# A change to a kernel

A Trainium2 kernel in Tile. Each change is traced through the code before it is run; then its result is given, and at the end why.

## The inputs

From the reference program:

~~~python
kernel_name = 'mk_seq_postln_d1_jaxref_r4_4c2e28'
~~~

The reference program's inputs, by name, type and shape:

~~~text
L0_attn_X: float32 [4, 2048, 256]
L0_attn_Wq: float32 [256, 256]
L0_attn_bq: float32 [256]
L0_attn_Wk: float32 [256, 256]
L0_attn_bk: float32 [256]
L0_attn_Wv: float32 [256, 256]
L0_attn_bv: float32 [256]
L0_ffn_router_w: float32 [256, 16]
L0_ffn_router_bias: float32 [16]
L0_ffn_expert_gate_w: float32 [15, 256, 128]
L0_ffn_expert_up_w: float32 [15, 256, 128]
L0_ffn_expert_down_w: float32 [15, 128, 256]
L0_ffn_conv_w: float32 [128, 256, 3]
L0_ffn_shared_up_w: float32 [256, 128]
L0_ffn_shared_down_w: float32 [128, 256]
~~~

## The kernel

This version passes the check below. Parts that the changes do not touch are left out, as marked.

~~~python
from contextlib import ExitStack
import concourse.bass as bass
import concourse.tile as tile
from concourse import mybir
from concourse.bass import ds
from concourse.masks import make_identity
from concourse._compat import with_exitstack
F32 = mybir.dt.float32
I32 = mybir.dt.int32
U32 = mybir.dt.uint32
AF = mybir.ActivationFunctionType
ALU = mybir.AluOpType
AX = mybir.AxisListType
PSUM = bass.MemoryType.PSUM
DRAM = bass.MemoryType.DRAM
P = 128
B, L, D = 4, 2048, 256
H, HD = 16, 16
BLK = 32
NB = L // BLK
NSEL = 256
NT = B * L
E, NI = 16, 128
TB = 512
# ... lines 25 to 31 left out
def constants(nc, pool):
    c = {}
    ident = pool.tile([P, P], F32, tag="ident", name="ident")
# ... lines 35 to 79 left out
        for row, value in pairs:
# ... lines 81 to 91 left out
    pick = pool.tile([P, P], F32, tag="pick", name="pick")
    turn = pool.tile([P, P], F32, tag="turn", name="turn")
    for a in range(2):
        half = slice(64 * a, 64 * a + 64)
# ... lines 96 to 113 left out
    c.update(ident=ident, perm=perm, j64=j64, base=base, modd=modd, meven=meven, iota=iota, eps=eps)
    return c
def project_any(tc, c, x, weights, tables, sums):
    nc = tc.nc
    ident = c["ident"]
    with ExitStack() as st:
        wp = st.enter_context(tc.tile_pool(name="a_w", bufs=1))
        p2 = st.enter_context(tc.tile_pool(name="a_2", bufs=3))
        p6 = st.enter_context(tc.tile_pool(name="a_6", bufs=6))
        ps_t = st.enter_context(tc.tile_pool(name="a_pt", bufs=3, space=PSUM))
        ps_p = st.enter_context(tc.tile_pool(name="a_pp", bufs=4, space=PSUM))
        wT, bs = [], []
        for i, (w, b) in enumerate(weights):
# ... lines 127 to 130 left out
            pt = ps_t.tile([P, 2, D], F32, tag="pt", name=f"ptw{i}")
# ... lines 132 to 140 left out
        for ch in range(NCHUNK):
# ... lines 142 to 146 left out
            for kc in range(2):
                pt = ps_t.tile([P, TB], F32, tag="pt", name=f"pt{ch}_{kc}")
# ... lines 149 to 179 left out
def select_any(tc, c, sums, nd, keep):
    nc = tc.nc
    ident, iota = c["ident"], c["iota"]
    qsum, ksum, vsum = sums
    with ExitStack() as st:
        p1 = st.enter_context(tc.tile_pool(name="b_1", bufs=1))
        p2 = st.enter_context(tc.tile_pool(name="b_2", bufs=2))
# ... lines 187 to 189 left out
        for half in range(2):
# ... lines 191 to 243 left out
        at = p1.tile([P, NSEL], U32, tag="at", name="at")
# ... lines 245 to 269 left out
        first = edge[:, 0:NSEL]
# ... lines 271 to 285 left out
        nc.vector.tensor_copy(keep["rows"], codeT[:, 0:2, :, :])
# ... lines 287 to 299 left out
        for par in range(2):
            half = slice(par * 64, par * 64 + 64)
# ... lines 302 to 328 left out
        for g4 in range(8):
# ... lines 330 to 334 left out
            lt = p2.tile([NB, 512], F32, tag="lt", name=f"lt{g4}")
            nc.scalar.copy(lt, pl[0:NB, :])
            for i in range(4):
                n = 4 * g4 + i
                cc, oc, b = n // 8, (n // 4) % 2, n % 4
# ... lines 340 to 349 left out
def attend_any(tc, c, tables, keep, att):
# ... lines 351 to 354 left out
    with ExitStack() as st:
        pg = st.enter_context(tc.tile_pool(name="c_g", bufs=3))
        p1 = st.enter_context(tc.tile_pool(name="c_1", bufs=1))
        p2 = st.enter_context(tc.tile_pool(name="c_2", bufs=2))
        ps_ = st.enter_context(tc.tile_pool(name="c_s", bufs=5))
        psS = st.enter_context(tc.tile_pool(name="c_ps", bufs=1, space=PSUM))
# ... lines 361 to 369 left out
        def scores(g, tp, s):
# ... lines 371 to 397 left out
            pS = psS.tile([P, 4, 512], F32, tag="pS", name=f"pS{g}_{tp}")
# ... lines 399 to 419 left out
            s["tiles"].append((sb, vt))
        def maxima(g, s):
# ... lines 422 to 431 left out
            mt = p2.tile([P, 8, 33], F32, tag="mt", name=f"mt{g}")
# ... lines 433 to 436 left out
        def values(g, tp, s):
            sb, vt = s["tiles"][tp]
            nc.vector.tensor_tensor(
                sb, sb, bcast(s["m"][:, 64 * tp : 64 * tp + 64], 32), op=ALU.subtract
            )
            for u in range(2):
                t = 2 * tp + u
                pr = sb[:, 32 * u : 32 * u + 32, :]
                nc.scalar.activation(pr, pr, AF.Exp, scale=0.25)
                pT = p2.tile([P, 32, 32], F32, tag="pT", name=f"pT{g}_{t}")
                nc.vector.transpose(
                    pT.rearrange("p s q -> p (s q)"), pr.rearrange("p s k -> p (s k)")
                )
                v = vbd[u]
                for j in range(4):
                    rows = slice(32 * j, 32 * j + 32)
                    nc.gpsimd.tensor_copy(v[rows, :, j, 0:HD], vt[rows, u])
                pO = psO.tile([P, 2, 512], F32, tag="pO", name=f"pO{g}_{t}")
                for n in range(32):
                    x, y = n % 4, n // 4
                    nc.tensor.matmul(
                        pO[32 * x : 32 * x + 32, y // 4, (y % 4) * 68 : (y % 4) * 68 + 68],
                        lhsT=pT[:, n, :],
                        rhs=v[:, n].rearrange("p j d -> p (j d)"),
                        start=True,
                        stop=True,
                    )
                ob = p2.tile([P, 32, 17], F32, tag="ob", name=f"ob{g}_{t}")
                nc.scalar.copy(
                    ob.rearrange("p (a n) d -> p a (n d)", a=2), pO[:, :, 0:272]
                )
                nc.vector.transpose(s["o"][:, t], ob.rearrange("p n d -> p d n"))
        def combine(g, s):
# ... lines 470 to 488 left out
            mx = p2.tile([P, 2, 33], F32, tag="mx", name=f"mx{g}")
# ... lines 490 to 554 left out
        last = None
        for g in range(17):
            s = {"tiles": []}
# ... lines 558 to 568 left out
            last = s
NBAND = 3 * NB - 2
NOFF = NSEL - NBAND
OT = (4 * NOFF + 31) // 32
# ... lines 573 to 575 left out
KROWS, KFULL = 21, 22
def project(tc, c, pool, x, weights, dram, xsum):
    nc = tc.nc
    ident = c["ident"]
    out = {}
    with ExitStack() as st:
        wp = st.enter_context(tc.tile_pool(name="a_w", bufs=1))
        p2 = st.enter_context(tc.tile_pool(name="a_2", bufs=3))
        p6 = st.enter_context(tc.tile_pool(name="a_6", bufs=6))
        ps_t = st.enter_context(tc.tile_pool(name="a_pt", bufs=2, space=PSUM))
# ... lines 586 to 588 left out
        for i, (w, b) in enumerate(weights):
            wn = wp.tile([P, 2, D], F32, tag=f"wn{i}", name=f"wn{i}")
            nc.scalar.dma_start(out=wn, in_=w.rearrange("(o p) f -> p o f", p=P))
            pt = ps_t.tile([P, 2, D], F32, tag="pt", name=f"ptw{i}")
            for kc in range(2):
                for oc in range(2):
                    nc.tensor.transpose(
                        pt[:, kc, oc * P : (oc + 1) * P], wn[:, oc, kc * P : (kc + 1) * P], ident
                    )
            wt = pool.tile([P, 2, D], F32, tag=f"wt{i}", name=f"wt{i}")
            nc.vector.tensor_copy(wt, pt)
            wT.append(wt)
            bt = pool.tile([P, 2], F32, tag=f"bt{i}", name=f"bt{i}")
            nc.scalar.dma_start(out=bt, in_=b.rearrange("(o p) -> p o", p=P))
            bs.append(bt)
# ... lines 604 to 606 left out
        for i in range(3):
            vt = wp.tile([P, 4, H, 17], F32, tag=f"vt{i}", name=f"vt{i}")
            nc.gpsimd.memset(vt[:, :, :, 16:17], 1.0)
            vts.append(vt)
        for ch in range(NCHUNK):
# ... lines 612 to 615 left out
            for kc in range(2):
                pt = ps_t.tile([P, TB], F32, tag="pt", name=f"pt{ch}_{kc}")
                for j in range(4):
                    nc.tensor.transpose(
                        pt[:, j * P : (j + 1) * P], xt[:, j, kc * P : (kc + 1) * P], ident
                    )
                nc.scalar.copy(xT[:, kc, :], pt)
# ... lines 623 to 629 left out
            for i, (whole, tab) in enumerate((("qT", "tabq"), ("kT", "tabk"), (None, "tabv"))):
                for oc in range(2):
# ... lines 632 to 644 left out
                    else:
                        vb.append(pj)
# ... lines 647 to 654 left out
            for half in range(2):
                pv = ps_v.tile([P, 2, D], F32, tag="pv", name=f"pv{ch}_{half}")
                for jj in range(2):
                    j = 2 * half + jj
                    for oc in range(2):
                        nc.tensor.transpose(
                            pv[:, jj, oc * P : (oc + 1) * P], vb[oc][:, j * P : (j + 1) * P], ident
                        )
                nc.vector.tensor_copy(
                    vt[:, 2 * half : 2 * half + 2, :, 0:HD],
# ... lines 665 to 672 left out
def select(tc, c, wts, xsum, nd, dram, keep):
    nc = tc.nc
    ident = c["ident"]
    with ExitStack() as st:
        p1 = st.enter_context(tc.tile_pool(name="b_1", bufs=1))
        p2 = st.enter_context(tc.tile_pool(name="b_2", bufs=2))
        pst = st.enter_context(tc.tile_pool(name="b_ps", bufs=1, space=PSUM))
        psl = st.enter_context(tc.tile_pool(name="b_pl", bufs=2, space=PSUM))
        sums = []
        for i in range(2):
# ... lines 683 to 700 left out
            sums.append(sm)
        qsum, ksum = sums
        vh = p1.tile([NB, B, D], F32, tag="vh", name="vh")
        for half in range(2):
            pv = psl.tile([P, 512], F32, tag="pl", name=f"pvh{half}")
            for bb in range(2):
                b = 2 * half + bb
# ... lines 708 to 715 left out
            nc.vector.scalar_tensor_tensor(
                vh[:, 2 * half : 2 * half + 2, :],
# ... lines 718 to 724 left out
        for half in range(2):
            nc.gpsimd.iota(
                dist[half * 64 : half * 64 + 64, :], pattern=[[-1, NB]], base=0,
# ... lines 728 to 737 left out
        for par, m in enumerate((c["meven"], c["modd"])):
            q = p1.tile([P, 2, B * NB], F32, tag=f"qpar{par}", name=f"qpar{par}")
            nc.vector.tensor_scalar(q, qsum, m, None, op0=ALU.mult)
            qpar.append(q)
        low_ps = pst.tile([P, 4, 512], F32, tag="low", name="low_ps")
        low4 = low_ps.rearrange("p c (o b k) -> p c o b k", o=2, b=B)
        for par in range(2):
            for oc in range(2):
                for b in range(B):
                    for cc in range(4):
                        rows = slice(32 * cc, 32 * cc + 32)
                        nc.tensor.matmul(
                            low4[par * 64 : par * 64 + 64, cc, oc, b, :],
# ... lines 751 to 763 left out
        off = p1.tile([P, 32, NB], F32, tag="off", name="off")
        nc.vector.tensor_tensor(off, norm, rep(pen, 32), op=ALU.min)
        ndv = nd.rearrange("(b o c e) (q k) -> b o e q c k", b=B, o=2, c=4, k=NB)
        nview = off.rearrange("p (c o b) k -> p c o b k", c=4, o=2)
# ... lines 768 to 791 left out
        at = p1.tile([P, R8], U32, tag="at", name="at")
        for i in range(ROUNDS):
            e = slice(8 * i, 8 * i + 8)
            nc.vector.max(out=vals[:, 0, e], in_=lst)
            nc.vector.max_index(at[:, e], vals[:, 0, e], lst)
# ... lines 797 to 799 left out
        nc.vector.tensor_copy(pos[:, 0, :], at)
# ... lines 801 to 840 left out
        NS = OT * 32
# ... lines 842 to 871 left out
        first = edge[:, 0:NS]
        nc.vector.tensor_scalar(keep["pen"][:, 0, :], first, -BIG, None, op0=ALU.mult)
# ... lines 874 to 885 left out
        nc.vector.scalar_tensor_tensor(
            code[:, 3, :], hq, 1.0, first, op0=ALU.add, op1=ALU.mult
        )
        nc.vector.tensor_scalar(code[:, 3, :], code[:, 3, :], -1.0, None, op0=ALU.add)
        codeT = p1.tile([P, 4, OT, 32], F32, tag="codeT", name="codeT")
# ... lines 891 to 893 left out
        coded = p1.tile([P, 4, OT, B], F32, tag="coded", name="coded")
        for i in range(4):
            for n in range(4):
                k0 = (n - OT * i) % 4
                t0, m = (OT * i + k0) // 4, (OT - k0 + 3) // 4
# ... lines 899 to 901 left out
        nc.vector.tensor_copy(keep["rows"][:, 0:2], coded[:, 0:2])
        nc.vector.tensor_copy(keep["code"], coded[:, 2:4])
        pc = psl.tile([P, 512], F32, tag="pl", name="pc")
        nc.tensor.matmul(
            pc[:, 0 : OT * B], lhsT=c["turn"],
            rhs=coded[:, 1].rearrange("p t b -> p (t b)"), start=True, stop=True,
        )
        nc.vector.tensor_copy(
            keep["rows"][:, 2], pc[:, 0 : OT * B].rearrange("p (t b) -> p t b", b=B)
        )
        pth = psl.tile([P, 512], F32, tag="pl", name="pth")
        nc.tensor.transpose(pth[:, 0:P], thr1.to_broadcast([P, P]), ident)
        thr = p1.tile([P, 2, 2, 2, B], F32, tag="thr", name="thr")
        for par in range(2):
            half = slice(par * 64, par * 64 + 64)
            v = pth[half, 0:P].rearrange("p (j e b o l) -> p j e b o l", j=2, e=2, b=8, o=2)
            for lo in range(2):
                nc.vector.tensor_copy(
                    thr[half, lo], v[:, :, par, 0:B, :, lo].rearrange("p j b o -> p j o b")
# ... lines 921 to 934 left out
        for g4 in range(8):
            pl = psl.tile([P, 512], F32, tag="pl", name=f"pl{g4}")
            for i in range(4):
                nc.tensor.transpose(
                    pl[0:NB, i * P : (i + 1) * P], lowe[:, 4 * g4 + i, :], ident
                )
            lt = p2.tile([NB, 512], F32, tag="lt", name=f"lt{g4}")
            nc.scalar.copy(lt, pl[0:NB, :])
            for i in range(4):
                n = 4 * g4 + i
                cc, oc, b = n // 8, (n // 4) % 2, n % 4
                for par in range(2):
                    f = oc * P + (cc * 2 + par) * HD
# ... lines 948 to 956 left out
        for b in range(B):
            for o in range(2):
                for par in range(2):
                    for cc in range(4):
                        eng = nc.sync if par == 0 else nc.scalar
                        dst = dram["low"][b, 2 * o + cc // 2, :, :, 2 * (cc % 2) + par, :]
                        eng.dma_start(
                            out=dst.rearrange("c w x -> w c x"),
                            in_=lv[par * 64 : par * 64 + 64, b, cc, o],
                        )
# ... lines 967 to 972 stand in the diff
    GALL = 4 * B
    with ExitStack() as st:
        p1 = st.enter_context(tc.tile_pool(name="c_1", bufs=1))
        p2 = st.enter_context(tc.tile_pool(name="c_2", bufs=2))
        p3 = st.enter_context(tc.tile_pool(name="c_3", bufs=3))
        dp = st.enter_context(tc.tile_pool(name="c_d", bufs=1, space=DRAM))
        ps4 = st.enter_context(tc.tile_pool(name="c_p4", bufs=1, space=PSUM))
        ps2 = st.enter_context(tc.tile_pool(name="c_p2", bufs=1, space=PSUM))
        ps1 = st.enter_context(tc.tile_pool(name="c_p1", bufs=1, space=PSUM))
        NQ = 3
        qts, kts = [], []
        for i in range(NQ):
            qts.append(p1.tile([P, L], F32, tag=f"qt{i}", name=f"qt{i}"))
            kts.append(p1.tile([P, L + 64], F32, tag=f"kt{i}", name=f"kt{i}"))
# ... lines 987 to 1009 left out
        for i in range(NO):
# ... lines 1011 to 1014 left out
            qos.append(q)
            kbd.append(k)
        vbd = p1.tile([P, 32, 4, 17], F32, tag="vbd", name="vbd")
# ... lines 1018 to 1023 stand in the diff
            s = {"q": qts[g % NQ], "k": kts[g % NQ]}
            for j in range(4):
                f = ds(64 * i + HD * j, HD)
                nc.sync.dma_start(
                    out=s["q"][32 * j : 32 * j + HD, :], in_=dram["qT"][f, b * L : (b + 1) * L]
                )
                nc.sync.dma_start(
# ... lines 1031 to 1037 stand in the diff
            b, i = g // 4, g % 4
            src = dram["v"][b * L : (b + 1) * L, 68 * i : 68 * i + 68]
            inner = src[32 : 32 + 64 * (NG - 1), :].rearrange("(g p) f -> p g f", p=64)
            h = NG // 2
            parts = []
            for n in range(2):
# ... lines 1044 to 1055 left out
                parts.append(v)
            groups[g]["v"] = parts
        def row_max(g, u):
            s = groups[g]
            pa = ps4.tile([P, 4, 512], F32, tag="pa", name=f"pm{g}_{u}")
            for w in range(2):
                for n in range(4):
                    for j in range(4):
# ... lines 1064 to 1094 stand in the diff
            pa = ps4.tile([P, 4, 512], F32, tag="pa", name=f"ps{g}_{u}")
            for gg in range(4):
# ... lines 1097 to 1132 stand in the diff
                return
            b, t = k // OT, k % OT
            n = k % NO
            gt = p1.tile([P, 2, 512], F32, tag="gt", name=f"gt{k}")
            gv = p1.tile([P, 512], F32, tag="gv", name=f"gv{k}")
            scr = dp.tile([P, 2, 512], F32, tag=f"scr{k % 4}", name=f"scr{k}")
            for i in range(3):
                nc.gpsimd.indirect_dma_start(
                    out=gt[:, i, :] if i < 2 else gv,
                    out_offset=None,
                    in_=rows_of[i],
                    in_offset=bass.IndirectOffsetOnAxis(
                        ap=keep["rows"][:, i, t, b : b + 1], axis=0
                    ),
                )
            nc.sync.dma_start(out=scr, in_=gt)
            for j in range(4):
                for i in range(2):
                    src = scr[32 * j : 32 * j + 32, i, :].rearrange("s (d q) -> d s q", q=32)
                    rows = slice(32 * j, 32 * j + HD)
                    nc.sync.dma_start(
                        out=qos[n][rows] if i == 0 else kbd[n][rows, :, j % 2, :], in_=src
                    )
            tiles[k] = {"n": n, "gv": gv}
        def parts_of(t, i):
            own = [n for n in range(4) if (4 * t + n) // OT == i]
            a, z = own[0], own[-1] + 1
# ... lines 1160 to 1180 stand in the diff
            )
            e = p1.tile([P, 32, 32], F32, tag="eo", name=f"eo{k}")
            nc.vector.tensor_tensor(
                e, pa.rearrange("p a y e k -> p (a y e) k"), bcast(r2, 32), op=ALU.subtract
            )
            nc.scalar.activation(e, e, AF.Exp, scale=0.25)
            eT = p2.tile([P, 32, 32], F32, tag="eT", name=f"eT{k}")
            nc.vector.transpose(
                eT.rearrange("p n q -> p (n q)"), e.rearrange("p n k -> p (n k)")
            )
            d["e"] = eT
            vt = p1.tile([P, 32, HD], F32, tag="vt", name=f"vt{k}")
            nc.vector.transpose(
                vt.rearrange("p s d -> p d s"), d["gv"].rearrange("p (d k) -> p d k", k=32)
            )
            for xx in range(4):
                rows = slice(32 * xx, 32 * xx + 32)
                nc.gpsimd.tensor_copy(vbd[rows, :, xx, 0:HD], vt[rows])
# ... lines 1199 to 1231 stand in the diff
            NS = OT * 32
            rows = slice(32 * i, 32 * i + 32)
            r = lists[b][rows]
            pen = p1.tile([P, 2, NS], F32, tag="penb", name=f"pen{g}")
            for e in range(2):
                nc.vector.stream_shuffle(pen[rows, e, :], keep["pen"][rows, e, :], [b] * 32)
            m = p1.tile([P, 2, NS], F32, tag="mo", name=f"mo{g}")
            nc.vector.tensor_tensor_scan(
                m[rows, 0, :], pen[rows, 0, :], r, -BIG, ALU.add, ALU.max
            )
            nc.vector.tensor_tensor_scan(
                m[rows, 0, ::-1], pen[rows, 1, ::-1], m[rows, 0, ::-1], -BIG, ALU.add, ALU.max
            )
            nc.vector.tensor_tensor(m[rows, 1, :], r, m[rows, 0, :], op=ALU.subtract)
            nc.scalar.activation(m[rows, 1, :], m[rows, 1, :], AF.Exp, scale=0.25)
            ts = range(OT * i // 4, (OT * i + OT - 1) // 4 + 1)
            pt = ps1.tile([P, 512], F32, tag="pt", name=f"pw{g}")
            mT = p1.tile([P, 3, 2, 32], F32, tag="moT", name=f"moT{g}")
            s["mx"] = mT
            p4 = pt[:, 0:192].rearrange("p (t u q) -> p t u q", t=3, u=2)
            for k, t in enumerate(ts):
# ... lines 1253 to 1274 stand in the diff
                )
                hot = p1.tile([P, 2, 3, 256], F32, tag="hot", name=f"hot{g}")
                for u in range(2):
                    nc.vector.tensor_tensor(
                        hot[:, u], rep(c["byq"], 3), bcast(code[:, u], 256), op=ALU.is_equal
                    )
# ... lines 1281 to 1297 stand in the diff
            )
            if part == 2:
                s.pop("hot")
                none = p2.tile([P, 64], F32, tag="none", name=f"none{g}")
                nm = s["off"][:, 16].rearrange("p j w -> p (j w)")
                mx = s["off"][:, 17].rearrange("p j w -> p (j w)")
                nc.vector.tensor_scalar(none, nm, 0.5, -1e9, op0=ALU.is_lt, op1=ALU.mult)
                nc.vector.scalar_tensor_tensor(
                    mx, mx, 0.25, none, op0=ALU.mult, op1=ALU.add
                )
        def merge(g):
            b, i = g // 4, g % 4
            s = groups.pop(g)
            lt = p1.tile([P, 16, 4, 18], F32, tag="lt", name=f"lt{g}")
            for cc in range(4):
                nc.sync.dma_start(
                    out=lt[32 * cc : 32 * cc + 32].rearrange("p w j x -> p (w j x)"),
                    in_=dram["low"][b, i, cc].rearrange("w j x -> (w j x)").unsqueeze(0)
                    .to_broadcast([32, 16 * 4 * 18]),
                )
            ob = s["ob"]
            ot = s["off"].rearrange("p d j w -> p w j d")
            w = p2.tile([P, 3, 16, 4], F32, tag="w", name=f"w{g}")
# ... lines 1321 to 1327 stand in the diff
            parts = (mb, ot[:, :, :, 17], lt[:, :, :, 17])
            for k in range(3):
                nc.vector.tensor_tensor(w[:, k], parts[k], top, op=ALU.subtract)
            nc.scalar.activation(w, w, AF.Exp)
            for k, src in enumerate((ob, ot, lt)):
# ... lines 1333 to 1344 left out
            nc.vector.tensor_tensor(res, ob[:, :, :, 0:HD], bcast(w[:, 0], HD), op=ALU.mult)
            nc.gpsimd.tensor_tensor(tmp, tmp, oo, op=ALU.add)
            nc.vector.tensor_tensor(res, res, tmp, op=ALU.add)
            nc.sync.dma_start(
                out=att[b * L : (b + 1) * L, 64 * i : 64 * i + 64].rearrange(
                    "(w p) f -> p w f", p=P
# ... lines 1351 to 1404 stand in the diff
def normalise(nc, pool, eps, z, out, name):
    st = pool.tile([P, 4, 6], F32, tag="ln_st", name=f"ln_st{name}")
    mv = pool.tile([P, 4, 2], F32, tag="ln_mv", name=f"ln_mv{name}")
# ... lines 1408 to 1421 left out
SEGT = SEG // P
MAXT = (2 * SEG + NE * (P - 1)) // P
TRASH = MAXT * P
def experts(tc, c, x, att, w, xs, out):
    nc = tc.nc
    ident, iota, eps = c["ident"], c["iota"], c["eps"]
    rw, rb, gw, uw, dw, cw, su, sd = w
    with ExitStack() as st:
        wp = st.enter_context(tc.tile_pool(name="d_w", bufs=1))
        p1 = st.enter_context(tc.tile_pool(name="d_1", bufs=1))
        dp = st.enter_context(tc.tile_pool(name="d_d", bufs=1, space=DRAM))
        p2 = st.enter_context(tc.tile_pool(name="d_2", bufs=2))
        p3 = st.enter_context(tc.tile_pool(name="d_3", bufs=3))
        p4 = st.enter_context(tc.tile_pool(name="d_4", bufs=4))
        px = st.enter_context(tc.tile_pool(name="d_x", bufs=2))
        pg = st.enter_context(tc.tile_pool(name="d_g", bufs=6))
        ps_m = st.enter_context(tc.tile_pool(name="d_pm", bufs=2, space=PSUM))
# ... lines 1439 to 1448 left out
        before = wp.tile([P, P], F32, tag="before", name="before")
# ... lines 1450 to 1468 left out
        for k in range(2):
            pm = ps_m.tile([P, TB], F32, tag="pm", name=f"pmc{k}")
            for tap in range(3):
                nc.tensor.transpose(
                    pm[:, tap * P : tap * P + P], cwn[:, k * P : k * P + P, tap], ident
# ... lines 1474 to 1479 left out
        def route(s, ch, xT):
# ... lines 1481 to 1489 left out
            pr = p2.tile([P, 4, E], F32, tag="pr", name=f"pr{ch}")
# ... lines 1491 to 1493 left out
            nc.vector.tensor_tensor(pr, lg, bcast(sc[:, 0, :], E), op=ALU.subtract)
            nc.scalar.activation(pr, pr, AF.Exp)
            nc.vector.tensor_reduce(sc[:, 1, :], pr, axis=AX.X, op=ALU.add)
            nc.vector.reciprocal(sc[:, 1, :], sc[:, 1, :])
            nc.vector.tensor_tensor(pr, pr, bcast(sc[:, 1, :], E), op=ALU.mult)
            m8 = p2.tile([P, 4, 8], F32, tag="m8", name=f"m8_{ch}")
            i8 = p2.tile([P, 4, 8], U32, tag="i8", name=f"i8_{ch}")
            for j in range(4):
                nc.vector.max(out=m8[:, j, :], in_=pr[:, j, :])
                nc.vector.max_index(i8[:, j, :], m8[:, j, :], pr[:, j, :])
# ... lines 1504 to 1526 left out
        def dense(s, ch):
            nonlocal prev
# ... lines 1529 to 1532 left out
            at = p2.tile([P, 4, D], F32, tag="at", name=f"da{ch}")
            nc.sync.dma_start(out=at, in_=att[tok, :].rearrange("(j p) f -> p j f", p=P))
            nc.gpsimd.tensor_tensor(xt, xt, at, op=ALU.add)
# ... lines 1536 to 1543 left out
            for k in range(2):
                pm = ps_m.tile([P, TB], F32, tag="pm", name=f"pmx{ch}_{k}")
                for j in range(4):
                    nc.tensor.transpose(
                        pm[:, j * P : j * P + P], x1[:, j, k * P : k * P + P], ident
                    )
                nc.scalar.copy(xT[:, k, 2 : TB + 2], pm)
# ... lines 1551 to 1573 left out
            for half in range(2):
                py = ps_y.tile([P, 2, D], F32, tag="py", name=f"py{ch}_{half}")
                for jj in range(2):
                    j = 2 * half + jj
# ... lines 1578 to 1581 left out
                a2 = acc[:, 2 * half : 2 * half + 2, :]
                nc.vector.tensor_tensor(a2, a2, py, op=ALU.add)
            nc.scalar.dma_start(out=accd[tok, :].rearrange("(j p) f -> p j f", p=P), in_=acc)
        def place(s, i):
            n = E * SEGT
            cnt = s["cnt"].rearrange("p e t -> p (e t)")
            pa = ps_m.tile([P, TB], F32, tag="pm", name=f"pla{i}")
            nc.tensor.matmul(pa[:, 0:n], lhsT=before, rhs=cnt, start=True, stop=True)
# ... lines 1590 to 1596 left out
            end, start, tiles, tend, adj = (sm[:, q, :] for q in range(5))
# ... lines 1598 to 1600 left out
            nc.vector.tensor_tensor(tiles, end, start, op=ALU.subtract)
            nc.vector.tensor_scalar(si, tiles, float(P - 1), None, op0=ALU.add)
            nc.vector.tensor_scalar(si, si, 7, None, op0=ALU.logical_shift_right)
            nc.vector.tensor_copy(tiles, si)
            nc.vector.tensor_tensor_scan(tend, ones[:, 0:E], tiles, 0.0, ALU.mult, ALU.add)
            nc.vector.tensor_tensor(adj, tend, tiles, op=ALU.subtract)
# ... lines 1607 to 1610 left out
            nc.vector.tensor_tensor(run2, run2, pa[:, 0:n], op=ALU.add)
# ... lines 1612 to 1631 left out
            nc.vector.tensor_copy(s["of"], tf)
        def scatter(s, i):
            for t in range(SEGT):
                for k in range(2):
# ... lines 1636 to 1641 left out
                    tc.declare_no_dep(
                        d.ins, group=f"scatter{i}", reason="no two choices have the same row"
                    )
                    tc.add_to_no_dep_group(f"scatter{i}", d.ins)
                    s["sent"].append(d.ins)
        PE = mybir.EngineType.PE
        tiles = {}
        def load(i, t):
            if t % 2 == 0:
# ... lines 1651 to 1664 left out
                for j in range(n):
                    tiles[i, t + j] = {"x": xr[:, j, :]}
        def turn(i, t):
            d = tiles[i, t]
            pm = ps_m.tile([P, TB], F32, tag="pm", name=f"sT{i}_{t}")
            for k in range(2):
                nc.tensor.transpose(pm[:, k * P : k * P + P], d["x"][:, k * P : k * P + P], ident)
            xT = p4.tile([P, 2, P], F32, tag="sxT", name=f"sxT{i}_{t}")
            nc.scalar.copy(xT.rearrange("p k n -> p (k n)"), pm[:, 0 : 2 * P])
            d["xT"] = xT
        def inner(i, t):
            d = tiles[i, t]
            e = nc.values_load(
                segs[i]["of"][0:1, t : t + 1], engines=[PE], min_val=0, max_val=NE - 1,
                skip_runtime_bounds_check_because="clamped to the last expert, and a count",
# ... lines 1680 to 1693 left out
        def turn_h(i, t):
            d = tiles[i, t]
            pm = ps_m.tile([P, TB], F32, tag="pm", name=f"hT{i}_{t}")
            nc.tensor.transpose(pm[:, 0:P], d["h"], ident)
# ... lines 1698 to 1700 left out
        def outer(i, t):
            d = tiles.pop((i, t))
            py = ps_y.tile([P, 2, D], F32, tag="py", name=f"sy{i}_{t}")
# ... lines 1704 to 1709 left out
            nc.scalar.copy(y, py[:, 0, :])
            nc.sync.dma_start(out=ys[i][t * P : (t + 1) * P, :], in_=y)
        def gather(s, i, cc):
            got = []
            for j in range(4):
                for k in range(2):
                    y = pg.tile([P, D], F32, tag=f"y{k}", name=f"y{i}_{cc}_{j}_{k}")
                    nc.gpsimd.indirect_dma_start(
                        out=y, out_offset=None, in_=ys[i],
                        in_offset=bass.IndirectOffsetOnAxis(
                            ap=s["back"][:, k, 4 * cc + j : 4 * cc + j + 1], axis=0
                        ),
                    )
                    got.append(y)
            return got
        def final(s, i, cc):
            ch = i * (SEGT // 4) + cc
# ... lines 1727 to 1729 left out
            got = gather(s, i, cc)
            for j in range(4):
                for k in range(2):
                    nc.vector.scalar_tensor_tensor(
                        acc[:, j, :], got[2 * j + k], s["w"][:, k, 4 * cc + j : 4 * cc + j + 1],
# ... lines 1735 to 1742 left out
        def first(i):
            s = {
                "x1": px.tile([P, SEGT, D], F32, tag="x1", name=f"x1_{i}"),
                "hot": px.tile([P, 2, E, SEGT], F32, tag="hot", name=f"hot{i}"),
                "cnt": px.tile([P, E, SEGT], F32, tag="cnt", name=f"cnt{i}"),
# ... lines 1748 to 1751 left out
                "of": px.tile([1, MAXT], I32, tag="of", name=f"of{i}"),
            }
            segs.append(s)
# ... lines 1755 to 1778 left out
        first(0)
        for e0 in range(0, NE, 5):
            es = slice(e0, e0 + 5)
# ... lines 1782 to 1791 left out
        for i in range(NSEG):
            if i + 1 < NSEG:
                first(i + 1)
            routed(i)
        for cc in range(nf):
            final(segs[-1], NSEG - 1, cc)
@with_exitstack
def kernel_body(ctx: ExitStack, tc, x, wq, bq, wk, bk, wv, bv, *rest):
# ... lines 1800 to 1802 left out
    of = out.flatten_outer_dims()
# ... lines 1804 to 1822 left out
    with tc.tile_pool(name="keepf", bufs=1) as kf:
        keep = {
            "rows": kf.tile([P, 3, OT, B], I32, tag="rows", name="rows"),
# ... lines 1826 to 1829 left out
        with tc.tile_pool(name="sumf", bufs=1) as sp:
# ... lines 1831 to 1847 left out
        with arms.Else():
            with ExitStack() as st:
# ... lines 1850 to 1866 left out
                with tc.tile_pool(name="sums", bufs=1) as sp:
                    sums = [
# ... lines 1869 to 1880 left out
def kernel(**inputs):
# ... lines 1882 to 1887 left out
    arrays, args = {}, []
    for name in _INS:
        a = _np.ascontiguousarray(inputs[name])
        arrays[f"in_{name}_dram"] = a
        args.append(
            nc.dram_tensor(
# ... lines 1894 to 1896 left out
    for i, (shape, dtype) in enumerate(_OUTS):
        dt = _mybir.dt.from_np(_np.dtype(dtype))
        args.append(nc.dram_tensor(f"out_{i}_dram", shape, dt, kind="ExternalOutput").ap())
# ... lines 1900 to 1903 left out
~~~

## The check

Each version is built for the chip and then run in the instruction-level simulator with its race detector on. The run must end, and the outputs must be finite and agree with the reference within bounds. A version can fail by a data race, a semaphore race, a deadlock, NaN or inf, wrong values, a read of memory that it has not written, or a refusal by the build. The simulator fills memory that was never written with NaN and refuses most reads of bytes that still belong to an earlier tile. Tile gives a tile its slot at its first write; tiles of one tag take their slots in the order in which the code first writes them, while other ready work may be reordered; a deadlock over slots is found when the kernel is built. The race detector takes semaphore waits and drains, with what follows from them, as order. Queue order serves between TensorE's matmuls and transposes, except in the row-tile case below; on another engine it does not order a compute instruction's write after an earlier compute instruction's read, whatever the distance. It also counts as data races, when nothing orders them, two engines on one PSUM bank and 32-partition quadrant, reads included; two matmuls from different row tiles of one tiling mode into one bank and quadrant; and two Pool instructions in which different Q7 cores both read or both write the same 16 partitions, the cores being counted from each operand's start partition. A wait on an engine's compute instruction covers its earlier compute instructions. Most reads of SBUF or PSUM bytes last written under another tensor's name are refused, padding included.

## Change 1, to the kernel above

~~~diff
--- before.py
+++ after.py
@@ -967,6 +967,12 @@
 def attend(tc, c, dram, keep, att):
     nc = tc.nc
     ident = c["ident"]
+    def matmul(*args, **kw):
+        return tc.keep_in_program_order(nc.tensor.matmul(*args, start=True, stop=True, **kw))
+    def add_matmul(*args, **kw):
+        return tc.keep_in_program_order(nc.tensor.matmul(*args, **kw))
+    def transpose(*args):
+        return tc.keep_in_program_order(nc.tensor.transpose(*args))
     rows_of = [dram[n].rearrange("n (h d) q -> (n h) (d q)", d=HD) for n in ("tabq", "tabk", "tabv")]
     NG = L // 64
     NU = NG // 4
@@ -1018,6 +1024,8 @@
         nc.vector.memset(vbd, 0.0)
         for xx in range(4):
             nc.vector.memset(vbd[32 * xx : 32 * xx + 32, :, xx, 16:17], 1.0)
+        po = ps1.tile([P, 512], F32, tag="po", name="po")
+        nc.vector.memset(po, 0.0)
         groups = {}
         def load(g):
             b, i = g // 4, g % 4
@@ -1031,7 +1039,7 @@
                     out=s["k"][32 * j : 32 * j + HD, BLK : BLK + L],
                     in_=dram["kT"][f, b * L : (b + 1) * L],
                 )
-            s["m"] = p2.tile([P, 4, 16], F32, tag="m", name=f"m{g}")
+            s["m"] = p2.tile([P, 2, 4, 8], F32, tag="m", name=f"m{g}")
             s["ob"] = p2.tile([P, 16, 4, 17], F32, tag="ob", name=f"ob{g}")
             groups[g] = s
         def load_v(g):
@@ -1064,31 +1072,27 @@
                         cc = (n + j) % 4
                         blk = 8 * u + 4 * w + cc
                         rows = slice(32 * j, 32 * j + KROWS)
-                        nc.tensor.matmul(
+                        matmul(
                             pa[32 * cc : 32 * cc + 32, j, 96 * w : 96 * w + 96],
                             lhsT=s["q"][rows, BLK * blk : BLK * blk + BLK],
                             rhs=s["k"][rows, BLK * blk : BLK * blk + 96],
-                            start=True,
-                            stop=True,
                         )
             nc.vector.tensor_reduce(
-                s["m"][:, :, 2 * u : 2 * u + 2],
+                s["m"][:, u // 4, :, 2 * (u % 4) : 2 * (u % 4) + 2],
                 pa[:, :, 0:192].rearrange("p j (w k) -> p j w k", k=96),
                 axis=AX.X,
                 op=ALU.max,
             )
-        def lay_max(g):
+        def lay_max(g, h):
             s = groups[g]
-            pt = ps1.tile([P, 512], F32, tag="pt", name=f"pmt{g}")
-            nc.tensor.transpose(pt[0:64, 0:P], s["m"].rearrange("p j w -> p (j w)"), ident)
-            mt = p2.tile([64, P], F32, tag="mt", name=f"mt{g}")
-            nc.scalar.activation(mt, pt[0:64, 0:P], AF.Copy, scale=-1.0)
+            pt = ps1.tile([P, 512], F32, tag="pt", name=f"pmt{g}_{h}")
+            transpose(pt[0:32, 0:P], s["m"][:, h].rearrange("p j w -> p (j w)"), ident)
+            mt = p2.tile([32, P], F32, tag="mt", name=f"mt{g}_{h}")
+            nc.scalar.activation(mt, pt[0:32, 0:P], AF.Copy, scale=-1.0)
             for j in range(4):
+                row = s["q"][32 * j + KROWS : 32 * j + KROWS + 1, 1024 * h : 1024 * h + 1024]
                 nc.scalar.dma_start(
-                    out=s["q"][32 * j + KROWS : 32 * j + KROWS + 1, :].rearrange(
-                        "o (w t) -> o w t", w=16
-                    ),
-                    in_=mt[16 * j : 16 * j + 16, :],
+                    out=row.rearrange("o (w t) -> o w t", w=8), in_=mt[8 * j : 8 * j + 8, :]
                 )
         def scores(g, u):
             s = groups[g]
@@ -1097,36 +1101,38 @@
                 w = 4 * u + gg
                 for j in range(4):
                     rows = slice(32 * j, 32 * j + KFULL)
-                    nc.tensor.matmul(
+                    matmul(
                         pa[:, j, 64 * gg : 64 * gg + 64],
                         lhsT=s["k"][rows, 64 * w : 64 * w + P],
                         rhs=s["q"][rows, 64 * w : 64 * w + 64],
-                        start=True,
-                        stop=True,
                     )
             e = p2.tile([P, 4, 256], F32, tag="e", name=f"e{g}_{u}")
             nc.scalar.activation(e, pa[:, :, 0:256], AF.Exp, scale=0.25)
             s["e", u] = e
-        def values(g, u, half):
+        def values(g, u):
             s = groups[g]
-            e = s["e", u]
-            if half == 0:
-                s["po"] = ps1.tile([P, 2, 4, 17], F32, tag="po", name=f"po{g}_{u}")
-            po = s["po"]
-            for gg in (2 * half, 2 * half + 1):
+            e = s.pop(("e", u))
+            for gg in range(4):
                 w = 4 * u + gg
                 v = s["v"][w // (NG // 2)][:, w % (NG // 2)]
                 for j in range(4):
-                    nc.tensor.matmul(
-                        po[64 * (gg % 2) : 64 * (gg % 2) + 64, gg // 2, j, :],
-                        lhsT=e[:, j, 64 * gg : 64 * gg + 64],
-                        rhs=v[:, j, :],
-                        start=True,
-                        stop=True,
-                    )
-            if half == 1:
-                nc.vector.tensor_copy(s["ob"][:, 2 * u : 2 * u + 2], po)
-                s.pop(("e", u))
+                    matmul(
+                        po[32 * j : 32 * j + 17, 64 * gg : 64 * gg + 64],
+                        lhsT=v[:, j, :],
+                        rhs=e[:, j, 64 * gg : 64 * gg + 64],
+                    )
+            oT = p2.tile([P, 256], F32, tag="oT", name=f"oT{g}_{u}")
+            nc.scalar.copy(oT, po[:, 0:256])
+            s["oT", u] = oT
+        def turn_values(g, u):
+            s = groups[g]
+            oT = s.pop(("oT", u))
+            for w in range(2):
+                transpose(po[:, 256 + P * w : 256 + P * w + P], oT[:, P * w : P * w + P], ident)
+            nc.vector.tensor_copy(
+                s["ob"][:, 2 * u : 2 * u + 2],
+                po[:, 256:512].rearrange("p (w j d) -> p w j d", w=2, j=4)[:, :, :, 0:17],
+            )
         tiles = {}
         def fetch(k):
             if k >= B * OT or k in tiles:
@@ -1160,21 +1166,24 @@
             if a == 0 or z - a == 1:
                 return [(a, z)]
             return [(a, a + 1), (a + 1, z)] if a == 1 else [(a, z)]
-        def off_scores(g, k):
-            s, d = groups[g], tiles[k]
+        def off_scores(k, half):
+            d = tiles[k]
             n = d["n"]
-            pa = ps2.tile([P, 2, 8, 2, 32], F32, tag="px", name=f"pS{k}")
-            for y in range(8):
+            if half == 0:
+                d["pa"] = ps2.tile([P, 2, 8, 2, 32], F32, tag="px", name=f"pS{k}")
+            pa = d["pa"]
+            for y in range(4 * half, 4 * half + 4):
                 for xx in range(4):
                     for a in range(2):
                         rows = slice(64 * a, 64 * a + 64)
-                        nc.tensor.matmul(
+                        matmul(
                             pa[32 * xx : 32 * xx + 32, a, y],
                             lhsT=qos[n][rows, 4 * y + xx, :],
                             rhs=kbd[n][rows, 4 * y + xx],
-                            start=True,
-                            stop=True,
                         )
+            if half == 0:
+                return
+            d.pop("pa")
             r2 = p2.tile([P, 32], F32, tag="r2", name=f"r2_{k}")
             nc.vector.tensor_reduce(
                 r2, pa.rearrange("p a y e k -> p (a y e) k"), axis=AX.X, op=ALU.max
@@ -1199,33 +1208,31 @@
             r2T = p2.tile([P, 32], F32, tag="r2T", name=f"r2T{k}")
             nc.vector.transpose(r2T, r2)
             d["r"] = r2T
-        def off_values(g, k):
+        def off_values(k):
             d = tiles[k]
             b, t = k // OT, k % OT
             po = ps2.tile([P, 2, 512], F32, tag="px", name=f"pO{k}")
             for y in range(8):
                 for j in range(4):
                     n = 16 * (j // 2) + 2 * y + j % 2
-                    nc.tensor.matmul(
+                    matmul(
                         po[32 * j : 32 * j + 32, y // 4, (y % 4) * 68 : (y % 4) * 68 + 68],
                         lhsT=d["e"][:, n, :],
                         rhs=vbd[:, n].rearrange("p x d -> p (x d)"),
-                        start=True,
-                        stop=True,
                     )
             pr = ps1.tile([P, 512], F32, tag="pt", name=f"pr{k}")
             for i in sorted({(4 * t + n) // OT for n in range(4)}):
                 own = [n for n in range(4) if (4 * t + n) // OT == i]
                 a, z = 32 * own[0], 32 * own[-1] + 32
                 rows = slice(32 * i, 32 * i + 32)
-                nc.tensor.matmul(
-                    pr[rows, a:z], lhsT=d["r"], rhs=c["pick"][:, a:z], start=True, stop=True
+                matmul(
+                    pr[rows, a:z], lhsT=d["r"], rhs=c["pick"][:, a:z]
                 )
                 o = 32 * (4 * t - OT * i)
                 nc.vector.tensor_copy(lists[b][rows, o + a : o + z], pr[rows, a:z])
             ob = p1.tile([P, 32, 17], F32, tag="obo", name=f"obo{k}")
             nc.scalar.copy(ob.rearrange("p (a n) d -> p a (n d)", a=2), po[:, :, 0:272])
-            nc.vector.transpose(sums[b][:, t], ob.rearrange("p n d -> p d n"))
+            nc.vector.transpose(sums[t], ob.rearrange("p n d -> p d n"))
         def off_weights(g):
             b, i = g // 4, g % 4
             s = groups[g]
@@ -1253,22 +1260,22 @@
                 for a, z in parts_of(t, i):
                     o = 32 * (4 * t - OT * i)
                     for u in range(2):
-                        nc.tensor.matmul(
+                        matmul(
                             p4[32 * a : 32 * z, k, u], lhsT=m[rows, u, o + 32 * a : o + 32 * z],
-                            rhs=ident[rows, rows], start=True, stop=True,
+                            rhs=ident[rows, rows],
                         )
             nc.gpsimd.memset(mT, 0.0)
             for k, t in enumerate(ts):
                 for a, z in parts_of(t, i):
                     sl = slice(32 * a, 32 * z)
                     nc.scalar.copy(mT[sl, k], p4[sl, k])
-                    o = sums[b][sl, t]
+                    o = sums[t][sl]
                     nc.gpsimd.tensor_tensor(o, o, rep(mT[sl, k, 1], 17), op=ALU.mult)
-        def off_sum(g, part):
+        def off_sum(g, part, half):
             b, i = g // 4, g % 4
             s = groups[g]
             ts = range(OT * i // 4, (OT * i + OT - 1) // 4 + 1)
-            if part == 0:
+            if part == 0 and half == 0:
                 code = p2.tile([P, 2, 3], F32, tag="codeg", name=f"codeg{g}")
                 nc.vector.tensor_scalar(
                     code, keep["code"][:, :, ts[0] : ts[0] + 3, b], -256.0 * i, None, op0=ALU.add
@@ -1281,17 +1288,23 @@
                 s["hot"] = hot
                 s["off"] = p2.tile([P, 18, 4, 16], F32, tag="oo", name=f"oo{g}")
             d0, d1 = 8 * part, min(8 * part + 8, 18)
-            ph = ps1.tile([P, 512], F32, tag="pt", name=f"ph{g}_{part}")
-            for d in range(d0, d1):
-                for cc in range(4):
-                    for k, t in enumerate(ts):
-                        nc.tensor.matmul(
+            if half == 0:
+                s["ph"] = ps1.tile([P, 512], F32, tag="pt", name=f"ph{g}_{part}")
+            ph = s["ph"]
+            e0, e1 = (d0, d0 + 4) if half == 0 else (d0 + 4, d1)
+            for d in range(e0, min(e1, d1)):
+                for k, t in enumerate(ts):
+                    for cc in range(4):
+                        add_matmul(
                             ph[32 * cc : 32 * cc + 32, 64 * (d - d0) : 64 * (d - d0) + 64],
-                            lhsT=sums[b][:, t, d, :] if d < 17 else s["mx"][:, k, 0, :],
+                            lhsT=sums[t][:, d, :] if d < 17 else s["mx"][:, k, 0, :],
                             rhs=s["hot"][:, d // 17, k, 64 * cc : 64 * cc + 64],
                             start=k == 0,
                             stop=k == 2,
                         )
+            if half == 0 and part < 2:
+                return
+            s.pop("ph")
             n = 64 * (d1 - d0)
             nc.scalar.copy(
                 s["off"][:, d0:d1].rearrange("p d j w -> p (d j w)"), ph[:, 0:n]
@@ -1321,7 +1334,8 @@
             t = p2.tile([P, 5, 16, 4], F32, tag="t", name=f"t{g}")
             mb, top = t[:, 3], t[:, 4]
             nc.vector.tensor_scalar(
-                mb, s["m"].rearrange("p j w -> p w j"), 0.25, None, op0=ALU.mult
+                mb.rearrange("p (h w) j -> p h w j", h=2),
+                s["m"].rearrange("p h j w -> p h w j"), 0.25, None, op0=ALU.mult
             )
             nc.vector.tensor_tensor(top, mb, ot[:, :, :, 17], op=ALU.max)
             nc.vector.tensor_tensor(top, top, lt[:, :, :, 17], op=ALU.max)
@@ -1351,54 +1365,71 @@
                 ),
                 in_=res.rearrange("p w j d -> p w (j d)"),
             )
-        lists, sums = {}, {}
+        lists = {}
+        sums = [p1.tile([P, 17, 32], F32, tag=f"o{t}", name=f"o{t}") for t in range(OT)]
         def off_steps():
             fetch(0)
-            for g in range(GALL):
+            for g in range(GALL + 1):
                 b, i = g // 4, g % 4
-                if i == 0:
-                    lists[b] = p2.tile([P, OT * 32], F32, tag="r", name=f"r{b}")
-                    sums[b] = p1.tile([P, OT, 17, 32], F32, tag="o", name=f"o{b}")
-                first = (OT * i + 3) // 4
-                last = (OT * i + OT - 1) // 4
-                for t in range(first, last + 1):
-                    k = b * OT + t
-                    fetch(k + 1)
-                    off_scores(g, k)
+                steps = [(0, 0), (0, 1), (1, 0), (1, 1), (2, 0)] if g > 0 else []
+                if g < GALL:
+                    if i == 0:
+                        lists[b] = p2.tile([P, OT * 32], F32, tag="r", name=f"r{b}")
+                    for t in range((OT * i + 3) // 4, (OT * i + OT - 1) // 4 + 1):
+                        k = b * OT + t
+                        fetch(k + 1)
+                        for half in range(2):
+                            off_scores(k, half)
+                            yield g
+                        for _ in range(2):
+                            if steps:
+                                off_sum(g - 1, *steps.pop(0))
+                                yield g
+                        off_values(k)
+                        tiles.pop(k)
+                        yield g
+                for step in steps:
+                    off_sum(g - 1, *step)
                     yield g
-                    off_values(g, k)
-                    tiles.pop(k)
+                if g < GALL:
+                    off_weights(g)
                     yield g
-                off_weights(g)
-                yield g
-                for part in range(3):
-                    off_sum(g, part)
-                    yield g
+            while True:
+                yield GALL + 1
         off = off_steps()
+        at = next(off)
+        def more(g):
+            nonlocal at
+            if at <= g:
+                at = next(off)
         load(0)
         load_v(0)
         for g in range(GALL + 1):
             if g + 1 < GALL:
                 load(g + 1)
+            laid = False
             for u in range(NU):
                 if g < GALL:
                     row_max(g, u)
                 if g > 0 and u > 0:
-                    values(g - 1, u - 1, 0)
+                    values(g - 1, u - 1)
+                more(g)
+                if g < GALL and u >= 4 and not laid and "ph" not in groups.get(g - 1, {}):
+                    lay_max(g, 0)
+                    laid = True
                 if g > 0:
                     scores(g - 1, u)
-                if g > 0 and u > 0:
-                    values(g - 1, u - 1, 1)
-                if g < GALL:
-                    next(off, None)
-                    if g % 4 == 0 and u in (3, 7):
-                        next(off, None)
+                    if u > 0:
+                        turn_values(g - 1, u - 1)
+                more(g)
             if g > 0:
-                for half in range(2):
-                    values(g - 1, NU - 1, half)
+                values(g - 1, NU - 1)
+            while at <= g:
+                more(g)
             if g < GALL:
-                lay_max(g)
+                lay_max(g, 1)
             if g > 0:
+                turn_values(g - 1, NU - 1)
                 merge(g - 1)
                 if g < GALL:
                     load_v(g)
~~~

### Trace

1. Hunks in order.
   - Wrappers `matmul`, `add_matmul` and `transpose` pass every TensorE instruction of `attend` through `tc.keep_in_program_order`.
   - `po` becomes one lasting tile of `ps1`, memset to zero once.
   - `s["m"]` becomes [P,2,4,8].
   - `row_max` indexes it by `u // 4`.
   - `lay_max(g, h)` runs twice per group, each with its own `pt` tile.
   - `scores` uses the wrapper.
   - `values` swaps its operands and copies to `oT`. `turn_values` transposes back.
   - `off_scores` and `off_sum` are split in halves. `d["pa"]` (tag `px`) and `s["ph"]` (tag `pt`) live across the split.
   - `sums` becomes nine tiles `o0..o8`.
   - `merge` reads the new layout of `m`.
   - `off_steps` runs `off_sum(g - 1)` inside group g. `more(g)` paces the generator.

2. Banks. `ps4` holds `pa` (4 x 2 KiB = 4 banks), `ps2` holds `px` (2), and `ps1` holds `pt` and `po` (1 each). The sum is 8, the whole of PSUM. So `pt` has exactly one slot, since `ps1` has `bufs=1`.

3. `po`. Are rows 17..31 of each quadrant written before `nc.scalar.copy(oT, po[:, 0:256])`? `nc.vector.memset(po, 0.0)` writes them under that name, and a matmul with M=17 leaves the data of inactive partitions alone, as the Trainium skill's PSUM page says. The transpose of `oT[:, 128w:128w+128]` puts window position on partitions and 32j+d on columns. Reading it as `w=2, j=4` and taking 0:17 gives position 64*(gg%2)+q, w = gg//2, the old layout. TensorE, ScalarE and VectorE share the bank, but as accesses to one tile, which Tile serialises.

4. Maxima. L=2048 gives NG=32 and NU=8. For u=0 the slice is half 0, windows 0:2; for u=5 it is half 1, windows 2:4; for u=7 it is half 1, windows 6:8. `lay_max` transposes 32 columns j*8+w into 32 rows, and `mt[8 * j : 8 * j + 8]` fills columns 1024h onward. Half 0 runs at u >= 4, after `row_max` 0..3. `merge` rearranges (h w) in the same way. Shapes and order agree.

5. `off_sum` accumulation. The loops are now d, then k, then cc. In quadrant cc the order is still k=0 (start), 1, 2 for one d before the next d. Starts in the other quadrants do not clear this quadrant's bits, because the zero region is bank x quadrant. The sums stay right.

6. `sums`. NBAND=190, NOFF=66, OT=(264+31)//32=9. Tiles of 17*32*4=2176 bytes, nine of them, replace one of the same total. Does a new batch overwrite tiles that `off_sum` of the previous group still needs? For i=3, `ts` is 6..8; the next batch's i=0 writes t=0..2, and its remaining steps finish in that same group. No overlap. The `moT` tile of group g is first written in `off_weights(g)`, after all steps of g-1.

7. Halves and the single slot of `pt`. Between `off_sum(.., half 0)` and half 1, does anything else take tag `pt`? The candidates are `pr` in `off_values`, `pt` in `off_weights`, and `lay_max`. Inside the generator the steps pop in pairs (0,0),(0,1), then (1,0),(1,1), so `off_values` falls between pairs, and `off_weights` comes after all five. Between yields, `lay_max(g, 0)` is guarded by `"ph" not in groups.get(g - 1, {})`. `lay_max(g, 1)` has no such guard and relies on `while at <= g: more(g)`.

8. What state does that loop leave? `more` runs the generator until it yields a value above g, which means that the first step of group g+1 has already run. For g=0..14 that step is `off_scores(k, 0)`, which opens only `px`. No other code uses `px` before half 1. Harmless.

9. Last group, g=15. At the start of iteration 15 the first half of `off_scores` for t=7 has run. The calls of `more(15)` are:
   - 1: half 1
   - 2, 3: steps (0,0), (0,1) of group 14
   - 4: values
   - 5, 6: both score halves of t=8
   - 7, 8: (1,0), (1,1)
   - 9: values
   - 10: (2,0)
   - 11: `off_weights(15)`, still yielding 15
   - 12: next pass

   `range(GALL + 1)` includes g=16. There `steps` holds five entries and `if g < GALL` skips the fetch loop, so call 12 runs `off_sum(15, 0, 0)` and yields 16. There are two calls per u, so this falls at u=5, and later calls do nothing as `at` is 16.

10. `off_sum(15, 0, 0)` makes `s["ph"] = ps1.tile(... tag="pt" ...)`, writes d=0..3 with `add_matmul`, and returns at `if half == 0 and part < 2`. The tile still awaits half 1 and the `nc.scalar.copy`. After the u loop, `lay_max(15, 1)` makes `pmt15_1` with tag `pt` and calls `transpose(pt[0:32, 0:P], ...)`. Half 1 of `ph` is issued only in iteration 16, at the first `more(16)`.

11. Can this resolve? The transpose into `pmt15_1` needs the only slot of `pt`, which is freed when every accessor of `ph15_0` is done, including half 1's matmuls and the copy. Those matmuls are TensorE instructions later in the code, and both go through `tc.keep_in_program_order`, so they must follow the transpose. The transpose waits for the release, the release for half 1, and half 1 for the transpose. The body of `keep_in_program_order` is not printed; its name states this order. The guard of `lay_max(15, 0)` does not help: that call ran at u=4 and looks at group 14.

12. Remaining places. In iteration 16 no `lay_max` runs, and `while at <= 16` finishes the steps before `merge(15)`. `oT` adds 2 KiB per partition; the full SBUF total cannot be formed from the printed lines.

13. Weighing. Values, layout and accumulation hold up. The one fault is the `pt` slot held half-filled across `lay_max(15, 1)`. It depends on no timing, and it would be met while the kernel is built, as a cycle over slots. The forecast is a deadlock, with the small doubt that the scheduler may be free to move half 1 ahead.

Verdict before the run: it deadlocks (chance of passing: 6 in 100).

### Result

The version deadlocked.

~~~text
DeadlockException: Deadlock detected!
Tile lt15_21663 (needed by I-21664, InstDMACopy from kernel.py::1326) is waiting for a slot of tag 'lt' of pool 'c_1' (bufs=1); all of that tag's slots are held by lt14_21129.
Tile pmt15_1_21118 (needed by I-21119, InstMatmult from kernel.py::975) is waiting for a slot of tag 'pt' of pool 'c_p1' (bufs=1); all of that tag's slots are held by ph15_0_20903.
If the tiles on a line above must be live at the same time, raise bufs= for their tag or give some of them another tag.
  line 1931, in kernel: with _tile.TileContext(nc) as tc:
~~~

## Trying a fix

Steps 9 to 11 found it: `ph15_0` is the holder of the single `pt` slot, and `pmt15_1`, from `lay_max(15, 1)`, is the waiter. The `lt15`/`lt14` line follows, since `turn_values(14, 7)` comes later on TensorE. A yield before the last pass's first step keeps `ph15_0` behind `lay_max(15, 1)`.

~~~diff
--- before.py
+++ after.py
@@ -1372,4 +1372,6 @@
             for g in range(GALL + 1):
                 b, i = g // 4, g % 4
+                if g == GALL:
+                    yield g
                 steps = [(0, 0), (0, 1), (1, 0), (1, 1), (2, 0)] if g > 0 else []
                 if g < GALL:
~~~

Call 12 of iteration 15 now yields 16 with no `ph` open, so `lay_max(15, 1)` finds `pt` free. Iteration 16 offers 16 calls for five steps and the final yield, all before `merge(15)`, and contains no `lay_max`. No tile or space is added. Earlier groups cross with only `px` open, and at u=4 their pairs are closed. The remaining risk is a race or a wrong value that the build's refusal hid. Chance of passing: 84 in 100.

The patched version passed the check.

The run confirms that the added yield removes the deadlock and that the check finds no second fault behind it; the patched version was not run on a chip. That the `lt` line follows from `turn_values(14, 7)` is inferred, since part of `merge` is left out; the run shows only that both lines go away with the one yield. The patch cures the fault for the check. In the code's order, the first half-step for group 15 moves from iteration 15 into iteration 16. A drain loop that also closes an open `ph` before `lay_max(g, 1)` is another place to mend, untested.

## Why change 1 failed

Slots deadlock when every slot of a tag is held by a tile whose remaining accesses must come after the instruction that asks for a slot of that tag. Here the tag has one slot, and program order on TensorE puts half 1 of `ph15_0` after the transpose into `pmt15_1`. The rule comes from the slot behaviour that the check describes and from the code's order. Before the change `off_sum` wrote all of `ph` and issued its copy in one call, so no yield fell while `pt` was half filled. After it, the split was safe only while each group's first piece was `off_scores(k, 0)`.

On a chip. The build stops while the instructions are being ordered, so no program exists and nothing reaches a chip.

The trace in hindsight. Steps 9 to 11 decided it, and the recount agrees. Step 12 gives the end of the work to "`while at <= 16` finishes the steps before `merge(15)`", but the calls inside the u loop are enough: five in the failing version and six in the patched version, done at u=2 in both, so the while body does not run in iteration 16. Step 11 inferred the behaviour of `keep_in_program_order` from its name; the result fits that reading and settles the doubt left open in step 13.

To carry over. When a generator hands out work that runs before its group tag is seen, trace the group boundary where the next piece changes kind. Check that the slots of a tag are not all held there by half-finished tiles when other code asks for that tag and the work that would finish them is ordered after it.
